# A change to a kernel

A Trainium2 kernel in raw Bass. Each change is traced through the code before it is run; then its result is given, and at the end why.

## The inputs

From the reference program:

~~~python
kernel_name = 'mk_prb_d1_jaxref_r8_3fcf5b'
~~~

The reference program's inputs, by name, type and shape:

~~~text
L0_attn_x: float32 [2, 512, 512]
L0_attn_Wq: float32 [4096, 512]
L0_attn_Wk: float32 [1024, 512]
L0_attn_Wv: float32 [1024, 512]
L0_attn_Wo: float32 [512, 4096]
L0_ffn_router_w: float32 [512, 16]
L0_ffn_router_b: float32 [16]
L0_ffn_router_bias: float32 [16]
L0_ffn_ew1: float32 [16, 512, 128]
L0_ffn_eb1: float32 [16, 128]
L0_ffn_ew2: float32 [16, 512, 128]
L0_ffn_eb2: float32 [16, 128]
L0_ffn_ew3: float32 [16, 128, 512]
L0_ffn_eb3: float32 [16, 512]
L0_ffn_sw1: float32 [512, 256]
L0_ffn_sb1: float32 [256]
L0_ffn_sw2: float32 [512, 256]
L0_ffn_sb2: float32 [256]
L0_ffn_sw3: float32 [256, 512]
L0_ffn_sb3: float32 [512]
~~~

## The kernel

This version passes the check below. Parts that the changes do not touch are left out, as marked.

~~~python
from contextlib import ExitStack
import numpy as np
import concourse.bass as bass
from concourse import mybir
F32 = mybir.dt.float32
F32R = mybir.dt.float32r
BF16 = mybir.dt.bfloat16
ALU = mybir.AluOpType
ACT = mybir.ActivationFunctionType
AX_X = mybir.AxisListType.X
P = 128
B, T, D = 2, 512, 512
TB = T // P
NB = B * TB
HC = D // P
HEADS, KV = 32, 8
G = HEADS // KV
E, GROUPS, TOPG, TOPK = 16, 4, 2, 2
EG = E // GROUPS
SLOTS = E + 2
PAIRS = SLOTS // 2
EPS = 1e-5
BIG = 3.0e38
MASKED = -1.0e38
TR_BANKS, ROUTE_BANK, GATE_BANKS = (5, 6), 7, (4, 5)
LT_BANKS = (3, 4)
UP_BANKS, LIN_BANKS, DOWN_BANKS = (0, 1), (2, 3), (4, 5, 6, 7)
B3_BANKS = UP_BANKS + LIN_BANKS
S_BANKS, PROJ_BANK, OUT_BANK, PT_BANKS, OT_BANK = (0, 1, 2), 3, 4, (5, 6), 7
FIRST_Q_BANKS, FIRST_KV_BANKS, FIRST_KT_BANK = (3, 0, 1, 2), (4, 5), 6
SHARE = [((0, 1), (2, 3)), ((0, 1), (2, 3)), ((0,), (1,), (2,), (3,)), ((0,), (1,), (2,), (3,))]
HALVES = [((0,), (1,)), ((0,), (1,)), ((0, 1), (2, 3)), ((0, 1), (2, 3))]
USES = 12
USE0 = [0, 2, 4, 8]
TRS = 10
TR0 = [0, 1, 3, 6]
Q_SLOT, Q_ORDER = (4, 0, 1, 3), (1, 2, 3, 5)
K_SLOT, K_ORDER, V_SLOT, V_ORDER = 2, 4, 4, 6
def wait_count(eng, sem, value):
    if not isinstance(value, int) or value > 0:
        eng.wait_ge(sem, value)
def count(per_step, g, b, k):
    return (2 * per_step) * g + (per_step * b + k)
def build(nc, x, wq, wk, wv, wo, experts, eb3, router_w, router_b, router_bias,
          q_cos, q_sin, k_rot, out):
    gate_rows = nc.dram_tensor("gate_rows", (E, B * T), F32).ap()
    xt = x.rearrange("(n p) d -> n p d", p=P)
    ot = out.rearrange("(n p) d -> n p d", p=P)
    with ExitStack() as ctx:
        def sb(name, shape, dt=F32, stack=ctx):
            return stack.enter_context(nc.sbuf_tensor(name, shape, dt))
        def sem(name):
            return ctx.enter_context(nc.semaphore(name))
        y = sb("y", [P, NB, D])
        xT_hi = sb("xT_hi", [P, HC, B * T], F32R)
        xT_lo = sb("xT_lo", [P, HC, B * T], F32R)
        ident = sb("ident", [P, P])
        ident16 = sb("ident16", [P, P], BF16)
        causal = sb("causal", [P, P], BF16)
        bank = [ctx.enter_context(nc.psum_tensor(f"bank{i}", [P, 512], F32)) for i in range(8)]
# ... lines 61 to 63 left out
        wkv_hi = sb("wkv_hi", [P, HC, 2, P], F32R)
        wkv_lo = sb("wkv_lo", [P, HC, 2, P], F32R)
# ... lines 66 to 83 left out
        before = sb("before", [P, E, E], stack=early)
# ... lines 85 to 102 left out
        wo_hi = sb("wo_hi", [P, G, D], F32R)
        wo_lo = sb("wo_lo", [P, G, D], F32R)
# ... lines 105 to 112 left out
        ksum = sb("ksum", [P, TB, P])
# ... lines 114 to 116 left out
        oT_hi = sb("oT_hi", [P, 2, G, P], F32R)
        oT_lo = sb("oT_lo", [P, 2, G, P], F32R)
# ... lines 119 to 140 left out
        w_hi_ok, w_split, wo_hi_ok, wo_split = sem("w_hi_ok"), sem("w_split"), sem("wo_hi_ok"), sem("wo_split")
        q_psum, q_turned, q_summed, q_hi_ok, q_split = (sem(n) for n in ("q_psum", "q_turned", "q_summed", "q_hi_ok", "q_split"))
        kv_psum, k_turned, k_summed, v_hi_ok, v_split = (sem(n) for n in ("kv_psum", "k_turned", "k_summed", "v_hi_ok", "v_split"))
        kT_psum, kT_hi_ok, kT_split = sem("kT_psum"), sem("kT_hi_ok"), sem("kT_split")
        s_psum, max_ok, exps_ok, rsum_ok, prob_ok = (sem(n) for n in ("s_psum", "max_ok", "exps_ok", "rsum_ok", "prob_ok"))
        pT_psum, pT_hi_ok, pT_split, pv_done = (sem(n) for n in ("pT_psum", "pT_hi_ok", "pT_split", "pv_done"))
        oT_hi_ok, oT_split, o_psum, o_added = (sem(n) for n in ("oT_hi_ok", "oT_split", "o_psum", "o_added"))
# ... lines 148 to 150 left out
        EXPERTS_DONE = NB
        @block.sync
        def _(sp):
            def load(slot, src):
                sp.dma_start(raw[:, slot, :], src).then_inc(raw_in[slot], 16)
# ... lines 156 to 164 left out
            sp.wait_ge(gT_copied, 1)
            sp.dma_start(gate_rows, gT[0:E, :]).then_inc(gate_stored, 16)
            sp.wait_ge(gate_stored, 16)
            for h in range(3):
                load(Q_SLOT[h], wq[h])
            load(K_SLOT, wk[0])
            load(Q_SLOT[3], wq[3])
            with sp.Fori(1, PAIRS) as q:
                for s in range(2):
                    sp.wait_ge(ew_split, 6 * q + (s - 1))
                    sp.dma_start(eraw[:, s, :], experts[bass.ds(2 * q + s, 1), :, :].rearrange("a p n -> (a p) n"))\
                      .then_inc(eraw_in[s], 16)
                for s in range(2):
                    sp.wait_ge(lin_ok, 4 * q + (s - 1))
                    sp.dma_start(gate[:, s, :], gate_rows[bass.ds(2 * q + (s - 2), 1), :].partition_broadcast(P)
                                 .rearrange("p a t -> p (a t)")).then_inc(gate_in[s], 16)
            sp.wait_ge(w_split, 1)
            load(V_SLOT, wv[0])
            sp.wait_ge(b3_added, EXPERTS_DONE)
# ... lines 184 to 186 left out
            def key_head(g, more):
                def row(t, n):
                    return t[bass.ds(n, 1), :, :].rearrange("a p n -> (a p) n")
                for c, order in enumerate((2, 3, 4, 5)):
                    sp.wait_ge(w_split, 6 * g + order)
                    load(c, row(wo, G * g + c))
                if more:
                    sp.wait_ge(w_split, 6 * g + V_ORDER)
                    load(Q_SLOT[0], row(wq, G * g + G))
                    for h in (1, 2):
                        sp.wait_ge(wo_split, 4 * g + h)
                        load(Q_SLOT[h], row(wq, G * g + (G + h)))
                    sp.wait_ge(wo_split, 4 * g + 3)
                    load(K_SLOT, row(wk, g + 1))
                    sp.wait_ge(wo_split, 4 * g + 4)
                    load(Q_SLOT[3], row(wq, G * g + (G + 3)))
                    sp.wait_ge(w_split, 6 * g + 7)
                    load(V_SLOT, row(wv, g + 1))
            with sp.Fori(0, KV - 1) as g:
                key_head(g, True)
            key_head(KV - 1, False)
            for n in range(NB):
                sp.wait_ge(o_added, 8 * (KV - 1) + n + 1)
                sp.dma_start(ot[n], y[:, n, :]).then_inc(stored, 16)
            sp.wait_ge(stored, 16 * NB)
        @block.gpsimd
        def _(pool):
# ... lines 214 to 249 left out
            def add_q(g, b, h):
                pool.wait_ge(q_turned, count(4, g, b, h + 1))
                wait_count(pool, q_split, count(4, g, b, h))
                nc.gpsimd.tensor_tensor(rot[:, 2, :], rot[:, 0, :], rot[:, 1, :], ALU.add).then_inc(q_summed, 1)
            def add_k(g, b, i):
                pool.wait_ge(k_turned, count(2, g, b, i + 1))
                nc.gpsimd.tensor_tensor(ksum[:, 2 * i:2 * i + 2, :], krot[:, 0], krot[:, 1], ALU.add)\
                    .then_inc(k_summed, 1)
            def split_q(g, h, used):
                wait_count(pool, q_psum, used)
                pool.wait_ge(raw_in[Q_SLOT[h]], 32 * g + 16)
                pool.sem_inc(pool_free, 1)
                split(wq_hi[:, h, :], wq_lo[:, h, :], raw[:, Q_SLOT[h], :], w_hi_ok, w_split, 6 * g + Q_ORDER[h])
            def split_kv(g, kv, used):
                slot, order = ((K_SLOT, K_ORDER), (V_SLOT, V_ORDER))[kv]
                wait_count(pool, kv_psum, used)
                pool.wait_ge(raw_in[slot], 32 * g + (16, 32)[kv])
                pool.sem_inc(pool_free, 1)
                src = raw[:, slot, :].rearrange("p (c o) -> p c o", c=HC)
                split(wkv_hi[:, :, kv, :], wkv_lo[:, :, kv, :], src, w_hi_ok, w_split, 6 * g + order)
            def normalise(g, b, i):
                pool.wait_ge(rsum_ok, count(4, g, b, i + 1))
                pool.sem_inc(pool_free, 1)
                for h in range(G):
                    row = prob[:, i % 2, h, 0:P * (i + 1)]
                    last = nc.gpsimd.tensor_scalar(row, row, rsum[:, G * i + h:G * i + h + 1], 1.0, ALU.mult, ALU.mult)
                last.then_inc(prob_ok, 1)
            split_q(0, 0, 0)
            split_q(0, 1, 0)
            split_q(0, 2, 0)
            split_kv(0, 0, 0)
            split_q(0, 3, 0)
            split_kv(0, 1, 0)
            for i in range(TB):
                add_q(0, 0, i)
                if i < 2:
                    add_k(0, 0, i)
            def step(g, b, more):
                ng, nb = (g, 1) if b == 0 else (g + 1, 0)
                for i in range(TB):
                    if (more or b == 0) and i in (1, 2):
                        add_k(ng, nb, i - 1)
                    normalise(g, b, i)
                    if more or b == 0:
                        add_q(ng, nb, i)
                    if b == 0 and more:
                        split_q(g + 1, i, count(4, g, 1, i + 1)) if i < 3 else None
                        if i == 2:
                            split_kv(g + 1, 0, count(2, g, 1, 2))
                        if i == 3:
                            split_q(g + 1, 3, count(4, g, 1, 4))
                            split_kv(g + 1, 1, count(2, g, 1, 2))
            with pool.Fori(0, KV - 1) as g:
                step(g, 0, True)
                step(g, 1, True)
# ... lines 305 to 307 left out
        def _(act):
            act.wait_ge(var_ready, 1)
            nc.scalar.activation(lnt[:, 1, :], lnt[:, 0, :], ACT.Sqrt).then_inc(std_ready, 1)
            for n in range(B * HC):
# ... lines 312 to 337 left out
            with act.Fori(1, PAIRS) as q:
                pair(q)
            act.wait_ge(b3_added, EXPERTS_DONE)
            def hi_q(g, b, h):
                act.wait_ge(q_summed, count(4, g, b, h + 1))
                nc.scalar.activation(q_hi[:, b, h, :], rot[:, 2, :], ACT.Copy).then_inc(q_hi_ok, 1)
            def hi_v(g, b, i, at=PROJ_BANK):
                act.wait_ge(k_turned, count(2, g, b, i + 1))
                src = bank[at].rearrange("p (n k o) -> p n k o", n=2, k=2)[:, :, 1, :]
                nc.scalar.activation(v_hi[:, b, 2 * i:2 * i + 2, :], src, ACT.Copy).then_inc(v_hi_ok, 1)
            def hi_kT(g, b, at=PROJ_BANK):
                act.wait_ge(kT_psum, count(1, g, b, 1))
                nc.scalar.activation(kT_hi[:, b, :], bank[at][:, :], ACT.Copy).then_inc(kT_hi_ok, 1)
            def exps(g, b, i, m):
                use = USE0[i] + m
                act.wait_ge(max_ok, count(USES, g, b, use + 1))
                for k, h in enumerate(SHARE[i][m]):
                    col = slice(G * i + h, G * i + h + 1)
                    last = nc.scalar.activation(prob[:, i % 2, h, 0:P * (i + 1)],
                                                bank[S_BANKS[use % 3]][:, 256 * k:256 * k + P * (i + 1)], ACT.Exp,
                                                bias=nmax[:, col], accum_out=psum_row[:, col])
                last.then_inc(exps_ok, 1)
            def hi_oT(pg, pb, pi):
                act.wait_ge(pv_done, count(TRS, pg, pb, TR0[pi] + pi + 1))
                wait_count(act, o_psum, count(4, pg, pb, pi - 1))
                nc.scalar.activation(oT_hi[:, pi % 2], bank[OT_BANK].rearrange("p (h t) -> p h t", h=G), ACT.Copy)\
                    .then_inc(oT_hi_ok, 1)
            def hi_pT(g, b, n):
                act.wait_ge(pT_psum, count(TRS, g, b, n + 1))
                wait_count(act, pv_done, count(TRS, g, b, n - 1))
                nc.scalar.activation(pT_hi[:, n % 2, :], bank[PT_BANKS[n % 2]][:, :], ACT.Copy).then_inc(pT_hi_ok, 1)
            for i in range(TB):
                hi_q(0, 0, i)
                if i < 2:
                    hi_v(0, 0, i, FIRST_KV_BANKS[i])
                elif i == 2:
                    hi_kT(0, 0, FIRST_KT_BANK)
            def slot(g, b, i, more, last):
                following = (g, 1) if b == 0 else (g + 1, 0)
                feeds = more or b == 0
                if feeds and i:
                    hi_q(*following, i - 1)
                elif i == 0 and last:
                    hi_q(g, b, TB - 1)
                values = [last[:2] + (TR0[last[2]] + j,) for j in range(last[2] + 1)] if last else []
                turns = [part for half in HALVES[i] for part in half]
                for k in range(TB):
                    if k < len(turns):
                        exps(g, b, i, turns[k])
                    if k == 0 and feeds:
                        if i in (1, 2):
                            hi_v(*following, i - 1)
                        if i == 3:
                            hi_kT(*following)
                    if k < len(values):
                        hi_pT(*values[k])
                if last:
                    hi_oT(*last)
                if b == 0 and i == 0:
                    wait_count(act, o_psum, 8 * g)
                    for c in range(G):
                        act.wait_ge(raw_in[c], 32 * g + 32)
                        nc.scalar.activation(wo_hi[:, c, :], raw[:, c, :], ACT.Copy).then_inc(wo_hi_ok, 1)
            def key_head(g, more, first=False):
                last = None if first else (g - 1, 1, TB - 1)
                for b in range(B):
                    for i in range(TB):
                        slot(g, b, i, more, last)
                        last = (g, b, i)
            key_head(0, True, first=True)
            with act.Fori(1, KV - 1) as g:
                key_head(g, True)
# ... lines 410 to 414 left out
        def _(dve):
# ... lines 416 to 530 left out
                nc.vector.tensor_tensor(y[:, n, :], y[:, n, :], bank[B3_BANKS[n % 4]][:, :], ALU.add)\
                    .then_inc(b3_added, 1)
            dve.wait_ge(tables_in, 48)
            def turn_q(g, b, h, at=PROJ_BANK):
                q = bank[at]
                dve.wait_ge(q_psum, count(4, g, b, h + 1))
                wait_count(dve, q_summed, count(4, g, b, h))
                nc.vector.tensor_tensor(rot[:, 0, :], q[:, :], qc[:, :], ALU.mult)
                nc.vector.tensor_tensor(rot[0:64, 1, :], q[64:128, :], qs[64:128, :], ALU.mult)
                nc.vector.tensor_tensor(rot[64:128, 1, :], q[0:64, :], qs[0:64, :], ALU.mult).then_inc(q_turned, 1)
            def lo_q(g, b, h):
                dve.wait_ge(q_hi_ok, count(4, g, b, h + 1))
                nc.vector.tensor_tensor(q_lo[:, b, h, :], rot[:, 2, :], q_hi[:, b, h, :].bitcast(F32), ALU.subtract)\
                    .then_inc(q_split, 1)
            def turn_k(g, b, i, at=PROJ_BANK):
                k = bank[at].rearrange("p (n k f o) -> p n k f o", n=2, k=2, f=2)[:, :, 0]
                table = kr[:, 2 * i:2 * i + 2]
                one, two = (krot[:, m].rearrange("p n (f o) -> p n f o", f=2) for m in range(2))
                dve.wait_ge(kv_psum, count(2, g, b, i + 1))
                wait_count(dve, k_summed, count(2, g, b, i))
                nc.vector.tensor_tensor(one, k, table[:, :, 0:1, :].broadcast_to([P, 2, 2, 64]), ALU.mult)
                nc.vector.tensor_tensor(two[:, :, 0, :], k[:, :, 1, :], table[:, :, 1, :], ALU.mult)
                nc.vector.tensor_tensor(two[:, :, 1, :], k[:, :, 0, :], table[:, :, 2, :], ALU.mult)\
                    .then_inc(k_turned, 1)
            def lo_v(g, b, i, at=PROJ_BANK):
                src = bank[at].rearrange("p (n k o) -> p n k o", n=2, k=2)[:, :, 1, :]
                dve.wait_ge(v_hi_ok, count(2, g, b, i + 1))
                nc.vector.tensor_tensor(v_lo[:, b, 2 * i:2 * i + 2, :], src, v_hi[:, b, 2 * i:2 * i + 2, :].bitcast(F32),
                                        ALU.subtract).then_inc(v_split, 1)
            def lo_kT(g, b, at=PROJ_BANK):
                dve.wait_ge(kT_hi_ok, count(1, g, b, 1))
                nc.vector.tensor_tensor(kT_lo[:, b, :], bank[at][:, :], kT_hi[:, b, :].bitcast(F32),
                                        ALU.subtract).then_inc(kT_split, 1)
            def maxima(g, b, i, m):
                heads = SHARE[i][m]
                use, k = USE0[i] + m, len(heads)
                s = bank[S_BANKS[use % 3]][:, :].rearrange("p (k s) -> p k s", k=k)[:, :, 0:P * (i + 1)]
                dve.wait_ge(s_psum, count(USES, g, b, use + 1))
                col = G * i + heads[0]
                nc.vector.tensor_reduce(nmax[:, col:col + k], s, AX_X, ALU.max, negate=True).then_inc(max_ok, 1)
            def inverse_sums(g, b, i):
                dve.wait_ge(exps_ok, count(USES, g, b, USE0[i] + len(SHARE[i])))
                nc.vector.reciprocal(rsum[:, G * i:G * i + G], psum_row[:, G * i:G * i + G]).then_inc(rsum_ok, 1)
            def lo_oT(pg, pb, pi):
                dve.wait_ge(oT_hi_ok, count(4, pg, pb, pi + 1))
                nc.vector.tensor_tensor(oT_lo[:, pi % 2], bank[OT_BANK].rearrange("p (h t) -> p h t", h=G),
                                        oT_hi[:, pi % 2].bitcast(F32), ALU.subtract).then_inc(oT_split, 1)
            def add_out(pg, pb, pi):
                dve.wait_ge(o_psum, count(4, pg, pb, pi + 1))
                n = TB * pb + pi
                nc.vector.tensor_tensor(y[:, n, :], y[:, n, :], bank[OUT_BANK][:, :], ALU.add).then_inc(o_added, 1)
            def lo_pT(g, b, n):
                dve.wait_ge(pT_hi_ok, count(TRS, g, b, n + 1))
                nc.vector.tensor_tensor(pT_lo[:, n % 2, :], bank[PT_BANKS[n % 2]][:, :],
                                        pT_hi[:, n % 2, :].bitcast(F32), ALU.subtract).then_inc(pT_split, 1)
            turn_q(0, 0, 0, FIRST_Q_BANKS[0])
            turn_k(0, 0, 0, FIRST_KV_BANKS[0])
            lo_q(0, 0, 0)
            lo_v(0, 0, 0, FIRST_KV_BANKS[0])
            turn_k(0, 0, 1, FIRST_KV_BANKS[1])
            turn_q(0, 0, 1, FIRST_Q_BANKS[1])
            lo_v(0, 0, 1, FIRST_KV_BANKS[1])
            lo_q(0, 0, 1)
            turn_q(0, 0, 2, FIRST_Q_BANKS[2])
            lo_kT(0, 0, FIRST_KT_BANK)
            lo_q(0, 0, 2)
            turn_q(0, 0, 3, FIRST_Q_BANKS[3])
            def slot(g, b, i, more, last):
                following = (g, 1) if b == 0 else (g + 1, 0)
                feeds = more or b == 0
                values = [last[:2] + (TR0[last[2]] + j,) for j in range(last[2] + 1)] if last else []
                parts = [part for half in HALVES[i] for part in half]
                if feeds and i in (1, 2):
                    turn_k(*following, i - 1)
                for k in range(TB):
                    for part in parts[:2] if k == 0 and len(parts) == 4 else parts[k + 1:k + 2] if len(parts) == 4 else parts[k:k + 1]:
                        maxima(g, b, i, part)
                    if k < len(values):
                        lo_pT(*values[k])
                    if k == 0:
                        if i:
                            if feeds:
                                lo_q(*following, i - 1)
                        else:
                            lo_q(g, b, TB - 1)
                        if feeds and i in (1, 2):
                            lo_v(*following, i - 1)
                        if feeds and i == 3:
                            lo_kT(*following)
                inverse_sums(g, b, i)
                if last:
                    lo_oT(*last)
                if feeds:
                    turn_q(*following, i)
                if last:
                    add_out(*last)
                if b == 0 and i == 0:
                    for c in range(G):
                        dve.wait_ge(wo_hi_ok, 4 * g + (c + 1))
                        nc.vector.tensor_tensor(wo_lo[:, c, :], raw[:, c, :], wo_hi[:, c, :].bitcast(F32),
                                                ALU.subtract).then_inc(wo_split, 1)
            def key_head(g, more, first=False):
                last = None if first else (g - 1, 1, TB - 1)
                for b in range(B):
                    for i in range(TB):
                        slot(g, b, i, more, last)
                        last = (g, b, i)
            key_head(0, True, first=True)
            with dve.Fori(1, KV - 1) as g:
                key_head(g, True)
            key_head(KV - 1, False)
            for j in range(TB):
                lo_pT(KV - 1, 1, TR0[TB - 1] + j)
            lo_oT(KV - 1, 1, TB - 1)
            add_out(KV - 1, 1, TB - 1)
        @block.tensor
        def _(pe):
            def product(dst, terms, stop=True):
                for k, (a_hi, a_lo, c_hi, c_lo) in enumerate(terms):
                    nc.tensor.matmul(dst, a_lo, c_hi, start=k == 0, stop=False)
                    nc.tensor.matmul(dst, a_hi, c_lo, start=False, stop=False)
                    last = nc.tensor.matmul(dst, a_hi, c_hi, start=False, stop=stop and k == len(terms) - 1)
                return last
# ... lines 654 to 729 left out
                down(q, 0)
            down(PAIRS - 1, 1)
            output_biases()
            def project_q(g, b, h, c, weights, at=PROJ_BANK):
                span = slice(b * T, (b + 1) * T)
                if c == 0 and weights:
                    pe.wait_ge(w_split, 6 * g + Q_ORDER[h])
                if c == 0 and at == PROJ_BANK:
                    if h == 0:
                        wait_count(pe, q_turned, count(4, g, b, 0))
                    elif h < 3:
                        pe.wait_ge(v_split, count(2, g, b, h))
                    else:
                        pe.wait_ge(kT_split, count(1, g, b, 1))
                q, col = bank[at][:, :], slice(c * P, (c + 1) * P)
                nc.tensor.matmul(q, wq_lo[:, h, col], xT_hi[:, c, span], start=c == 0, stop=False)
                nc.tensor.matmul(q, wq_hi[:, h, col], xT_lo[:, c, span], start=False, stop=False)
                last = nc.tensor.matmul(q, wq_hi[:, h, col], xT_hi[:, c, span], start=False, stop=c == HC - 1)
                if c == HC - 1:
                    last.then_inc(q_psum, 1)
            def project_kv(g, b, i, weights, at=PROJ_BANK):
                if weights:
                    pe.wait_ge(w_split, 6 * g + 6)
                if at == PROJ_BANK:
                    pe.wait_ge(q_turned, count(4, g, b, i + 1))
                for k in range(2):
                    n = TB * b + 2 * i + k
                    cols = slice(n * P, (n + 1) * P)
                    last = product(bank[at][:, k * 2 * P:(k + 1) * 2 * P],
                                   [(xT_hi[:, c, cols], xT_lo[:, c, cols],
                                     wkv_hi[:, c].rearrange("p k o -> p (k o)"),
                                     wkv_lo[:, c].rearrange("p k o -> p (k o)")) for c in range(HC)])
                last.then_inc(kv_psum, 1)
            def transpose_k(g, b, at=PROJ_BANK):
                if at == PROJ_BANK:
                    pe.wait_ge(q_turned, count(4, g, b, 3))
                pe.wait_ge(k_summed, count(2, g, b, 2))
                for k in range(TB):
                    last = nc.tensor.transpose(bank[at][:, k * P:(k + 1) * P], ksum[:, k, :], ident[:, :])
                last.then_inc(kT_psum, 1)
            def scores(g, b, i, half):
                if i == 0:
                    pe.wait_ge(kT_split, count(1, g, b, 1))
                    pe.wait_ge(q_split, count(4, g, b, (2, 4)[half]))
                width = max(256, P * (i + 1))
                cols = slice(i * P, (i + 1) * P)
# ... lines 776 to 787 left out
            def transpose_p(g, b, i, j):
                n = TR0[i] + j
                if j == 0:
                    pe.wait_ge(prob_ok, count(4, g, b, i + 1))
                wait_count(pe, pT_split, count(TRS, g, b, n - 1))
                for h in range(G):
                    last = nc.tensor.transpose(bank[PT_BANKS[n % 2]][:, h * P:(h + 1) * P],
                                               prob[:, i % 2, h, j * P:(j + 1) * P], ident[:, :])
                last.then_inc(pT_psum, 1)
            def values(g, b, i, j):
                n = TR0[i] + j
                pe.wait_ge(pT_split, count(TRS, g, b, n + 1))
                if j == 0:
                    wait_count(pe, oT_split, count(4, g, b, i))
                a_hi, a_lo, c_hi, c_lo = v_hi[:, b, j, :], v_lo[:, b, j, :], pT_hi[:, n % 2, :], pT_lo[:, n % 2, :]
                nc.tensor.matmul(bank[OT_BANK][:, :], a_lo, c_hi, start=j == 0, stop=False)
                nc.tensor.matmul(bank[OT_BANK][:, :], a_hi, c_lo, start=False, stop=False)
                nc.tensor.matmul(bank[OT_BANK][:, :], a_hi, c_hi, start=False, stop=j == i).then_inc(pv_done, 1)
            def project_out(pg, pb, pi, wo_of=None):
                if wo_of is not None:
                    pe.wait_ge(wo_split, 4 * wo_of + 4)
                pe.wait_ge(oT_split, count(4, pg, pb, pi + 1))
                wait_count(pe, o_added, count(4, pg, pb, pi))
                product(bank[OUT_BANK][:, :],
                        [(oT_hi[:, pi % 2, h], oT_lo[:, pi % 2, h], wo_hi[:, h, :], wo_lo[:, h, :])
                         for h in range(G)]).then_inc(o_psum, 1)
            pe.wait_ge(b3_added, EXPERTS_DONE)
            project_kv(0, 0, 0, True, FIRST_KV_BANKS[0])
            for h in range(G):
                if h == 1:
                    project_kv(0, 0, 1, True, FIRST_KV_BANKS[1])
                for c in range(HC):
                    project_q(0, 0, h, c, True, FIRST_Q_BANKS[h])
                if h == 2:
                    transpose_k(0, 0, FIRST_KT_BANK)
            def slot(g, b, i, more, last):
                ng, nb = (g, 1) if b == 0 else (g + 1, 0)
                feeds = more or b == 0
                scores(g, b, i, 0)
                if last:
                    for j in range(min(2, last[2] + 1)):
                        transpose_p(*last, j)
                scores(g, b, i, 1)
                chunks = list(range(HC)) if feeds else []
                if last:
                    for j in range(last[2] + 1):
                        values(*last, j)
                        if j + 2 <= last[2]:
                            transpose_p(*last, j + 2)
                        if chunks and 1 <= j < 3 and last[2] >= 2:
                            project_q(ng, nb, i, chunks.pop(0), b == 1)
                for c in chunks:
                    project_q(ng, nb, i, c, b == 1)
                if last:
                    project_out(*last, wo_of=g if b == 0 and i == 1 else None)
                if feeds:
                    if i < 2:
                        project_kv(ng, nb, i, b == 1)
                    elif i == 2:
                        transpose_k(ng, nb)
            def key_head(g, more, first=False):
                last = None if first else (g - 1, 1, TB - 1)
                for b in range(B):
                    for i in range(TB):
                        slot(g, b, i, more, last)
                        last = (g, b, i)
            key_head(0, True, first=True)
            with pe.Fori(1, KV - 1) as g:
                key_head(g, True)
            key_head(KV - 1, False)
            last = (KV - 1, 1, TB - 1)
            transpose_p(*last, 0)
            transpose_p(*last, 1)
            for j in range(TB):
                values(*last, j)
                if j + 2 < TB:
                    transpose_p(*last, j + 2)
            project_out(*last)
def rotary_tables():
    half = P // 2
    inv = 1.0 / 500000.0 ** (np.arange(0, P, 2, dtype=np.float32) / P)
# ... lines 869 to 881 left out
def kernel(L0_attn_x, L0_attn_Wq, L0_attn_Wk, L0_attn_Wv, L0_attn_Wo, L0_ffn_router_w, L0_ffn_router_b,
# ... lines 883 to 886 left out
    def heads(w, n):
        return np.asarray(w).reshape(n, P, HC, P).transpose(0, 3, 2, 1).reshape(n, P, D)
# ... lines 889 to 916 left out
    args = [nc.dram_tensor(k, a.shape, mybir.dt.from_np(a.dtype), kind="ExternalInput").ap()
            for k, a in arrays.items()]
    result = nc.dram_tensor("result", (B * T, D), F32, kind="ExternalOutput").ap()
# ... lines 920 to 923 left out
~~~

## The check

Each version is built for the chip and then run in the instruction-level simulator with its race detector on. The run must end, and the outputs must be finite and agree with the reference within bounds. A version can fail by a data race, a semaphore race, a deadlock, NaN or inf, wrong values, a read of memory that it has not written, or a refusal by the build. The simulator fills memory that was never written with NaN and refuses most reads of bytes that still belong to an earlier tile. The race detector takes semaphore waits and drains, with what follows from them, as order. Queue order serves between TensorE's matmuls and transposes, except in the row-tile case below; on another engine it does not order a compute instruction's write after an earlier compute instruction's read, whatever the distance. It also counts as data races, when nothing orders them, two engines on one PSUM bank and 32-partition quadrant, reads included; two matmuls from different row tiles of one tiling mode into one bank and quadrant; and two Pool instructions in which different Q7 cores both read or both write the same 16 partitions, the cores being counted from each operand's start partition. A wait on an engine's compute instruction covers its earlier compute instructions. Most reads of SBUF or PSUM bytes last written under another tensor's name are refused, padding included.

## Change 1, to the kernel above

~~~diff
--- before.py
+++ after.py
@@ -34,13 +34,16 @@
 USE0 = [0, 2, 4, 8]
 TRS = 10
 TR0 = [0, 1, 3, 6]
-Q_SLOT, Q_ORDER = (4, 0, 1, 3), (1, 2, 3, 5)
-K_SLOT, K_ORDER, V_SLOT, V_ORDER = 2, 4, 4, 6
+Q_SLOT, Q_ORDER = (4, 0, 1, 3), (1, 2, 4, 6)
+K_SLOT, K_ORDER, V_SLOT, V_ORDER = 2, 3, 4, 5
 def wait_count(eng, sem, value):
     if not isinstance(value, int) or value > 0:
         eng.wait_ge(sem, value)
 def count(per_step, g, b, k):
     return (2 * per_step) * g + (per_step * b + k)
+def block_before(g, b, i, n=1):
+    i -= n
+    return (g, b, i) if i >= 0 else (g, 0, i + TB) if b else (g - 1, 1, i + TB)
 def build(nc, x, wq, wk, wv, wo, experts, eb3, router_w, router_b, router_bias,
           q_cos, q_sin, k_rot, out):
     gate_rows = nc.dram_tensor("gate_rows", (E, B * T), F32).ap()
@@ -165,10 +168,9 @@
             sp.wait_ge(gT_copied, 1)
             sp.dma_start(gate_rows, gT[0:E, :]).then_inc(gate_stored, 16)
             sp.wait_ge(gate_stored, 16)
-            for h in range(3):
+            for h in range(G):
                 load(Q_SLOT[h], wq[h])
             load(K_SLOT, wk[0])
-            load(Q_SLOT[3], wq[3])
             with sp.Fori(1, PAIRS) as q:
                 for s in range(2):
                     sp.wait_ge(ew_split, 6 * q + (s - 1))
@@ -187,20 +189,20 @@
             def key_head(g, more):
                 def row(t, n):
                     return t[bass.ds(n, 1), :, :].rearrange("a p n -> (a p) n")
-                for c, order in enumerate((2, 3, 4, 5)):
+                for c, order in enumerate((Q_ORDER[1], Q_ORDER[2], K_ORDER, Q_ORDER[3])):
                     sp.wait_ge(w_split, 6 * g + order)
                     load(c, row(wo, G * g + c))
                 if more:
                     sp.wait_ge(w_split, 6 * g + V_ORDER)
                     load(Q_SLOT[0], row(wq, G * g + G))
-                    for h in (1, 2):
-                        sp.wait_ge(wo_split, 4 * g + h)
-                        load(Q_SLOT[h], row(wq, G * g + (G + h)))
+                    sp.wait_ge(wo_split, 4 * g + 1)
+                    load(Q_SLOT[1], row(wq, G * g + (G + 1)))
                     sp.wait_ge(wo_split, 4 * g + 3)
+                    load(Q_SLOT[2], row(wq, G * g + (G + 2)))
                     load(K_SLOT, row(wk, g + 1))
                     sp.wait_ge(wo_split, 4 * g + 4)
                     load(Q_SLOT[3], row(wq, G * g + (G + 3)))
-                    sp.wait_ge(w_split, 6 * g + 7)
+                    sp.wait_ge(w_split, 6 * g + (6 + Q_ORDER[0]))
                     load(V_SLOT, row(wv, g + 1))
             with sp.Fori(0, KV - 1) as g:
                 key_head(g, True)
@@ -276,29 +278,38 @@
                 last.then_inc(prob_ok, 1)
             split_q(0, 0, 0)
             split_q(0, 1, 0)
+            split_kv(0, 0, 0)
             split_q(0, 2, 0)
-            split_kv(0, 0, 0)
+            split_kv(0, 1, 0)
             split_q(0, 3, 0)
-            split_kv(0, 1, 0)
-            for i in range(TB):
-                add_q(0, 0, i)
-                if i < 2:
-                    add_k(0, 0, i)
+            add_k(0, 0, 0)
+            add_q(0, 0, 0)
+            add_k(0, 0, 1)
+            add_q(0, 0, 1)
+            add_q(0, 0, 2)
+            add_q(0, 0, 3)
             def step(g, b, more):
                 ng, nb = (g, 1) if b == 0 else (g + 1, 0)
+                feeds = more or b == 0
                 for i in range(TB):
-                    if (more or b == 0) and i in (1, 2):
-                        add_k(ng, nb, i - 1)
+                    if feeds and i:
+                        add_q(ng, nb, i - 1)
                     normalise(g, b, i)
-                    if more or b == 0:
+                    if feeds and i < 2:
+                        add_k(ng, nb, i)
+                    if feeds and i == TB - 1:
                         add_q(ng, nb, i)
-                    if b == 0 and more:
-                        split_q(g + 1, i, count(4, g, 1, i + 1)) if i < 3 else None
-                        if i == 2:
+                    if more:
+                        if (b, i) == (0, 1):
+                            split_q(g + 1, 0, count(4, g, 1, 1))
+                        if (b, i) == (0, 2):
+                            split_q(g + 1, 1, count(4, g, 1, 2))
                             split_kv(g + 1, 0, count(2, g, 1, 2))
-                        if i == 3:
+                        if (b, i) == (0, 3):
+                            split_q(g + 1, 2, count(4, g, 1, 3))
+                            split_kv(g + 1, 1, count(2, g, 1, 2))
+                        if (b, i) == (1, 0):
                             split_q(g + 1, 3, count(4, g, 1, 4))
-                            split_kv(g + 1, 1, count(2, g, 1, 2))
             with pool.Fori(0, KV - 1) as g:
                 step(g, 0, True)
                 step(g, 1, True)
@@ -343,6 +354,8 @@
                 nc.scalar.activation(q_hi[:, b, h, :], rot[:, 2, :], ACT.Copy).then_inc(q_hi_ok, 1)
             def hi_v(g, b, i, at=PROJ_BANK):
                 act.wait_ge(k_turned, count(2, g, b, i + 1))
+                if i == 0:
+                    wait_count(act, pv_done, count(TRS, g, b, TR0[TB - 1] + 2 - 2 * TRS))
                 src = bank[at].rearrange("p (n k o) -> p n k o", n=2, k=2)[:, :, 1, :]
                 nc.scalar.activation(v_hi[:, b, 2 * i:2 * i + 2, :], src, ACT.Copy).then_inc(v_hi_ok, 1)
             def hi_kT(g, b, at=PROJ_BANK):
@@ -366,44 +379,44 @@
                 act.wait_ge(pT_psum, count(TRS, g, b, n + 1))
                 wait_count(act, pv_done, count(TRS, g, b, n - 1))
                 nc.scalar.activation(pT_hi[:, n % 2, :], bank[PT_BANKS[n % 2]][:, :], ACT.Copy).then_inc(pT_hi_ok, 1)
-            for i in range(TB):
-                hi_q(0, 0, i)
-                if i < 2:
-                    hi_v(0, 0, i, FIRST_KV_BANKS[i])
-                elif i == 2:
-                    hi_kT(0, 0, FIRST_KT_BANK)
-            def slot(g, b, i, more, last):
+            hi_v(0, 0, 0, FIRST_KV_BANKS[0])
+            hi_q(0, 0, 0)
+            hi_v(0, 0, 1, FIRST_KV_BANKS[1])
+            hi_q(0, 0, 1)
+            hi_kT(0, 0, FIRST_KT_BANK)
+            hi_q(0, 0, 2)
+            hi_q(0, 0, 3)
+            def slot(g, b, i, more, begun):
                 following = (g, 1) if b == 0 else (g + 1, 0)
                 feeds = more or b == 0
+                last = block_before(g, b, i)
+                values = [last[:2] + (TR0[last[2]] + j,) for j in range(last[2] + 1)] if begun else []
+                if i == 0 and begun:
+                    hi_q(g, b, TB - 1)
+                for part in HALVES[i][0]:
+                    exps(g, b, i, part)
+                for v in values[:2]:
+                    hi_pT(*v)
+                for part in HALVES[i][1]:
+                    exps(g, b, i, part)
                 if feeds and i:
                     hi_q(*following, i - 1)
-                elif i == 0 and last:
-                    hi_q(g, b, TB - 1)
-                values = [last[:2] + (TR0[last[2]] + j,) for j in range(last[2] + 1)] if last else []
-                turns = [part for half in HALVES[i] for part in half]
-                for k in range(TB):
-                    if k < len(turns):
-                        exps(g, b, i, turns[k])
-                    if k == 0 and feeds:
-                        if i in (1, 2):
-                            hi_v(*following, i - 1)
-                        if i == 3:
-                            hi_kT(*following)
-                    if k < len(values):
-                        hi_pT(*values[k])
-                if last:
+                for v in values[2:]:
+                    hi_pT(*v)
+                if feeds and i < 2:
+                    hi_v(*following, i)
+                if feeds and i == 2:
+                    hi_kT(*following)
+                if begun:
                     hi_oT(*last)
-                if b == 0 and i == 0:
+                if b == 0 and i == 1:
                     wait_count(act, o_psum, 8 * g)
                     for c in range(G):
                         act.wait_ge(raw_in[c], 32 * g + 32)
                         nc.scalar.activation(wo_hi[:, c, :], raw[:, c, :], ACT.Copy).then_inc(wo_hi_ok, 1)
             def key_head(g, more, first=False):
-                last = None if first else (g - 1, 1, TB - 1)
-                for b in range(B):
-                    for i in range(TB):
-                        slot(g, b, i, more, last)
-                        last = (g, b, i)
+                for n in range(B * TB):
+                    slot(g, n // TB, n % TB, more, n > 0 or not first)
             key_head(0, True, first=True)
             with act.Fori(1, KV - 1) as g:
                 key_head(g, True)
@@ -531,11 +544,12 @@
                 nc.vector.tensor_tensor(y[:, n, :], y[:, n, :], bank[B3_BANKS[n % 4]][:, :], ALU.add)\
                     .then_inc(b3_added, 1)
             dve.wait_ge(tables_in, 48)
-            def turn_q(g, b, h, at=PROJ_BANK):
+            def turn_q(g, b, h, at=PROJ_BANK, between=lambda: None):
                 q = bank[at]
                 dve.wait_ge(q_psum, count(4, g, b, h + 1))
                 wait_count(dve, q_summed, count(4, g, b, h))
                 nc.vector.tensor_tensor(rot[:, 0, :], q[:, :], qc[:, :], ALU.mult)
+                between()
                 nc.vector.tensor_tensor(rot[0:64, 1, :], q[64:128, :], qs[64:128, :], ALU.mult)
                 nc.vector.tensor_tensor(rot[64:128, 1, :], q[0:64, :], qs[0:64, :], ALU.mult).then_inc(q_turned, 1)
             def lo_q(g, b, h):
@@ -583,11 +597,11 @@
                 dve.wait_ge(pT_hi_ok, count(TRS, g, b, n + 1))
                 nc.vector.tensor_tensor(pT_lo[:, n % 2, :], bank[PT_BANKS[n % 2]][:, :],
                                         pT_hi[:, n % 2, :].bitcast(F32), ALU.subtract).then_inc(pT_split, 1)
+            turn_k(0, 0, 0, FIRST_KV_BANKS[0])
             turn_q(0, 0, 0, FIRST_Q_BANKS[0])
-            turn_k(0, 0, 0, FIRST_KV_BANKS[0])
-            lo_q(0, 0, 0)
             lo_v(0, 0, 0, FIRST_KV_BANKS[0])
             turn_k(0, 0, 1, FIRST_KV_BANKS[1])
+            lo_q(0, 0, 0)
             turn_q(0, 0, 1, FIRST_Q_BANKS[1])
             lo_v(0, 0, 1, FIRST_KV_BANKS[1])
             lo_q(0, 0, 1)
@@ -595,52 +609,60 @@
             lo_kT(0, 0, FIRST_KT_BANK)
             lo_q(0, 0, 2)
             turn_q(0, 0, 3, FIRST_Q_BANKS[3])
-            def slot(g, b, i, more, last):
+            lo_q(0, 0, 3)
+            def slot(g, b, i, more, begun, begun2):
                 following = (g, 1) if b == 0 else (g + 1, 0)
                 feeds = more or b == 0
-                values = [last[:2] + (TR0[last[2]] + j,) for j in range(last[2] + 1)] if last else []
-                parts = [part for half in HALVES[i] for part in half]
-                if feeds and i in (1, 2):
-                    turn_k(*following, i - 1)
-                for k in range(TB):
-                    for part in parts[:2] if k == 0 and len(parts) == 4 else parts[k + 1:k + 2] if len(parts) == 4 else parts[k:k + 1]:
-                        maxima(g, b, i, part)
-                    if k < len(values):
-                        lo_pT(*values[k])
-                    if k == 0:
-                        if i:
-                            if feeds:
-                                lo_q(*following, i - 1)
-                        else:
-                            lo_q(g, b, TB - 1)
-                        if feeds and i in (1, 2):
-                            lo_v(*following, i - 1)
-                        if feeds and i == 3:
-                            lo_kT(*following)
+                last = block_before(g, b, i)
+                values = [last[:2] + (TR0[last[2]] + j,) for j in range(last[2] + 1)] if begun else []
+                ahead = list(HALVES[i][0])
+                if feeds and i:
+                    if i == 1:
+                        turn_q(*following, i - 1)
+                    else:
+                        turn_q(*following, i - 1, between=lambda: maxima(g, b, i, ahead.pop(0)))
+                if i == 0 and begun:
+                    lo_q(g, b, TB - 1)
+                for part in ahead:
+                    maxima(g, b, i, part)
+                for v in values[:2]:
+                    lo_pT(*v)
+                for part in HALVES[i][1]:
+                    maxima(g, b, i, part)
+                if feeds and i:
+                    lo_q(*following, i - 1)
+                for v in values[2:3]:
+                    lo_pT(*v)
+                if feeds and i < 2:
+                    turn_k(*following, i)
+                for v in values[3:]:
+                    lo_pT(*v)
                 inverse_sums(g, b, i)
-                if last:
+                if feeds and i < 2:
+                    lo_v(*following, i)
+                if feeds and i == 2:
+                    lo_kT(*following)
+                if begun:
                     lo_oT(*last)
-                if feeds:
+                if feeds and i == 3:
                     turn_q(*following, i)
-                if last:
-                    add_out(*last)
-                if b == 0 and i == 0:
+                if begun2:
+                    add_out(*block_before(g, b, i, 2))
+                if b == 0 and i == 1:
                     for c in range(G):
                         dve.wait_ge(wo_hi_ok, 4 * g + (c + 1))
                         nc.vector.tensor_tensor(wo_lo[:, c, :], raw[:, c, :], wo_hi[:, c, :].bitcast(F32),
                                                 ALU.subtract).then_inc(wo_split, 1)
             def key_head(g, more, first=False):
-                last = None if first else (g - 1, 1, TB - 1)
-                for b in range(B):
-                    for i in range(TB):
-                        slot(g, b, i, more, last)
-                        last = (g, b, i)
+                for n in range(B * TB):
+                    slot(g, n // TB, n % TB, more, n > 0 or not first, n > 1 or not first)
             key_head(0, True, first=True)
             with dve.Fori(1, KV - 1) as g:
                 key_head(g, True)
             key_head(KV - 1, False)
             for j in range(TB):
                 lo_pT(KV - 1, 1, TR0[TB - 1] + j)
+            add_out(KV - 1, 1, TB - 2)
             lo_oT(KV - 1, 1, TB - 1)
             add_out(KV - 1, 1, TB - 1)
         @block.tensor
@@ -735,34 +757,34 @@
                 if c == 0 and weights:
                     pe.wait_ge(w_split, 6 * g + Q_ORDER[h])
                 if c == 0 and at == PROJ_BANK:
-                    if h == 0:
-                        wait_count(pe, q_turned, count(4, g, b, 0))
-                    elif h < 3:
-                        pe.wait_ge(v_split, count(2, g, b, h))
+                    if h < 2:
+                        pe.wait_ge(v_split, count(2, g, b, h + 1))
+                    elif h == 2:
+                        pe.wait_ge(kT_split, count(1, g, b, 1))
                     else:
-                        pe.wait_ge(kT_split, count(1, g, b, 1))
+                        pe.wait_ge(q_turned, count(4, g, b, 3))
                 q, col = bank[at][:, :], slice(c * P, (c + 1) * P)
                 nc.tensor.matmul(q, wq_lo[:, h, col], xT_hi[:, c, span], start=c == 0, stop=False)
                 nc.tensor.matmul(q, wq_hi[:, h, col], xT_lo[:, c, span], start=False, stop=False)
                 last = nc.tensor.matmul(q, wq_hi[:, h, col], xT_hi[:, c, span], start=False, stop=c == HC - 1)
                 if c == HC - 1:
                     last.then_inc(q_psum, 1)
-            def project_kv(g, b, i, weights, at=PROJ_BANK):
-                if weights:
-                    pe.wait_ge(w_split, 6 * g + 6)
-                if at == PROJ_BANK:
-                    pe.wait_ge(q_turned, count(4, g, b, i + 1))
-                for k in range(2):
-                    n = TB * b + 2 * i + k
-                    cols = slice(n * P, (n + 1) * P)
-                    last = product(bank[at][:, k * 2 * P:(k + 1) * 2 * P],
-                                   [(xT_hi[:, c, cols], xT_lo[:, c, cols],
-                                     wkv_hi[:, c].rearrange("p k o -> p (k o)"),
-                                     wkv_lo[:, c].rearrange("p k o -> p (k o)")) for c in range(HC)])
-                last.then_inc(kv_psum, 1)
+            def project_kv(g, b, i, k, weights, at=PROJ_BANK):
+                if weights and k == 0:
+                    pe.wait_ge(w_split, 6 * g + V_ORDER)
+                if at == PROJ_BANK and k == 0:
+                    pe.wait_ge(q_turned, count(4, g, b, i))
+                n = TB * b + 2 * i + k
+                cols = slice(n * P, (n + 1) * P)
+                last = product(bank[at][:, k * 2 * P:(k + 1) * 2 * P],
+                               [(xT_hi[:, c, cols], xT_lo[:, c, cols],
+                                 wkv_hi[:, c].rearrange("p k o -> p (k o)"),
+                                 wkv_lo[:, c].rearrange("p k o -> p (k o)")) for c in range(HC)])
+                if k == 1:
+                    last.then_inc(kv_psum, 1)
             def transpose_k(g, b, at=PROJ_BANK):
                 if at == PROJ_BANK:
-                    pe.wait_ge(q_turned, count(4, g, b, 3))
+                    pe.wait_ge(q_turned, count(4, g, b, 2))
                 pe.wait_ge(k_summed, count(2, g, b, 2))
                 for k in range(TB):
                     last = nc.tensor.transpose(bank[at][:, k * P:(k + 1) * P], ksum[:, k, :], ident[:, :])
@@ -803,54 +825,59 @@
                 nc.tensor.matmul(bank[OT_BANK][:, :], a_lo, c_hi, start=j == 0, stop=False)
                 nc.tensor.matmul(bank[OT_BANK][:, :], a_hi, c_lo, start=False, stop=False)
                 nc.tensor.matmul(bank[OT_BANK][:, :], a_hi, c_hi, start=False, stop=j == i).then_inc(pv_done, 1)
-            def project_out(pg, pb, pi, wo_of=None):
-                if wo_of is not None:
-                    pe.wait_ge(wo_split, 4 * wo_of + 4)
-                pe.wait_ge(oT_split, count(4, pg, pb, pi + 1))
-                wait_count(pe, o_added, count(4, pg, pb, pi))
-                product(bank[OUT_BANK][:, :],
-                        [(oT_hi[:, pi % 2, h], oT_lo[:, pi % 2, h], wo_hi[:, h, :], wo_lo[:, h, :])
-                         for h in range(G)]).then_inc(o_psum, 1)
+            def project_out(pg, pb, pi, h, wo_of=None):
+                if h == 0:
+                    if wo_of is not None:
+                        pe.wait_ge(wo_split, 4 * wo_of + 4)
+                    pe.wait_ge(oT_split, count(4, pg, pb, pi + 1))
+                    wait_count(pe, o_added, count(4, pg, pb, pi))
+                dst, k = bank[OUT_BANK][:, :], pi % 2
+                nc.tensor.matmul(dst, oT_lo[:, k, h], wo_hi[:, h, :], start=h == 0, stop=False)
+                nc.tensor.matmul(dst, oT_hi[:, k, h], wo_lo[:, h, :], start=False, stop=False)
+                last = nc.tensor.matmul(dst, oT_hi[:, k, h], wo_hi[:, h, :], start=False, stop=h == G - 1)
+                if h == G - 1:
+                    last.then_inc(o_psum, 1)
             pe.wait_ge(b3_added, EXPERTS_DONE)
-            project_kv(0, 0, 0, True, FIRST_KV_BANKS[0])
+            project_kv(0, 0, 0, 0, True, FIRST_KV_BANKS[0])
+            project_kv(0, 0, 0, 1, True, FIRST_KV_BANKS[0])
             for h in range(G):
                 if h == 1:
-                    project_kv(0, 0, 1, True, FIRST_KV_BANKS[1])
+                    project_kv(0, 0, 1, 0, True, FIRST_KV_BANKS[1])
+                    project_kv(0, 0, 1, 1, True, FIRST_KV_BANKS[1])
                 for c in range(HC):
                     project_q(0, 0, h, c, True, FIRST_Q_BANKS[h])
                 if h == 2:
                     transpose_k(0, 0, FIRST_KT_BANK)
-            def slot(g, b, i, more, last):
+            def slot(g, b, i, more, begun, begun2):
                 ng, nb = (g, 1) if b == 0 else (g + 1, 0)
-                feeds = more or b == 0
+                last, last2 = block_before(g, b, i), block_before(g, b, i, 2)
+                steps_q, steps_kv, steps_out = [], [], []
+                if more or b == 0:
+                    steps_q = [lambda c=c: project_q(ng, nb, i, c, b == 1) for c in range(HC)]
+                    if i < 2:
+                        steps_kv = [lambda k=k: project_kv(ng, nb, i, k, b == 1) for k in range(2)]
+                    elif i == 2:
+                        steps_kv = [lambda: transpose_k(ng, nb)]
+                if begun2:
+                    wo_of = g if b == 0 and i == 2 else None
+                    steps_out = [lambda h=h: project_out(*last2, h, wo_of) for h in range(G)]
+                fill = steps_q + steps_out if i == TB - 1 else steps_kv + steps_out + steps_q
                 scores(g, b, i, 0)
-                if last:
-                    for j in range(min(2, last[2] + 1)):
-                        transpose_p(*last, j)
+                n = last[2] + 1 if begun else 0
+                for j in range(min(2, n)):
+                    transpose_p(*last, j)
                 scores(g, b, i, 1)
-                chunks = list(range(HC)) if feeds else []
-                if last:
-                    for j in range(last[2] + 1):
-                        values(*last, j)
-                        if j + 2 <= last[2]:
-                            transpose_p(*last, j + 2)
-                        if chunks and 1 <= j < 3 and last[2] >= 2:
-                            project_q(ng, nb, i, chunks.pop(0), b == 1)
-                for c in chunks:
-                    project_q(ng, nb, i, c, b == 1)
-                if last:
-                    project_out(*last, wo_of=g if b == 0 and i == 1 else None)
-                if feeds:
-                    if i < 2:
-                        project_kv(ng, nb, i, b == 1)
-                    elif i == 2:
-                        transpose_k(ng, nb)
+                for j in range(n):
+                    if fill:
+                        fill.pop(0)()
+                    values(*last, j)
+                    if j + 2 < n:
+                        transpose_p(*last, j + 2)
+                for work in fill:
+                    work()
             def key_head(g, more, first=False):
-                last = None if first else (g - 1, 1, TB - 1)
-                for b in range(B):
-                    for i in range(TB):
-                        slot(g, b, i, more, last)
-                        last = (g, b, i)
+                for n in range(B * TB):
+                    slot(g, n // TB, n % TB, more, n > 0 or not first, n > 1 or not first)
             key_head(0, True, first=True)
             with pe.Fori(1, KV - 1) as g:
                 key_head(g, True)
@@ -859,10 +886,12 @@
             transpose_p(*last, 0)
             transpose_p(*last, 1)
             for j in range(TB):
+                project_out(KV - 1, 1, TB - 2, j)
                 values(*last, j)
                 if j + 2 < TB:
                     transpose_p(*last, j + 2)
-            project_out(*last)
+            for h in range(G):
+                project_out(*last, h)
 def rotary_tables():
     half = P // 2
     inv = 1.0 / 500000.0 ** (np.arange(0, P, 2, dtype=np.float32) / P)
~~~

### Trace

1. Hunks in diff order.
 - Constants: Q_ORDER, K_ORDER and V_ORDER renumber `w_split` ranks. `block_before` steps back n blocks.
 - SP: initial weight loads reordered, and key_head waits rewritten over `w_split` and `wo_split` for `raw` slots 0 to 4.
 - Pool: prologue split and add order, `step` reordered (`rot`, `krot`, `ksum`, wq/wkv splits).
 - ACT: `hi_v` gains a `pv_done` wait, the prologue is reordered, `slot` is rewritten, and the wo split moves to i == 1.
 - DVE: `turn_q` gets `between`, the prologue is reordered, `slot` is rewritten, and add_out runs two blocks late.
 - PE: project_q waits change; project_kv is split by k; transpose_k waits for one turn fewer; project_out is split by h and runs two blocks late; `slot` uses a fill list; the tail follows.

2. Do the ranks agree with Pool's order? The prologue issues q0, q1, k, q2, v, q3, and the orders are 1, 2, 3, 4, 5, 6. In `step` the order is (0,1): q0; (0,2): q1, k; (0,3): q2, v; (1,0): q3. The same ranks result for g+1. Closed.

3. Can SP overwrite a live `raw` slot? wo rows 0 to 3 wait for ranks 2, 4, 3, 6. Those are the splits of slots 0 (q1), 1 (q2), 2 (k), 3 (q3). Slot 4 takes wq of g+1 after V_ORDER = 5, and wv after 6g+7. Slots 1 and 2 are reloaded after `wo_split` 4g+3, which is the third wo row. Slot 0 needs 4g+1 and slot 3 needs 4g+4. The reloads of slots 0 to 3 are covered by the DVE subtraction, which itself follows the ACT read through `wo_hi_ok`; slot 4 and the wo rows are covered by Pool's splits through `w_split`. Closed.

4. PE's PROJ_BANK sequence in steady state, bank 3: kv0, q0, kv1, q1, kT, q2, q3.
 - kv0 waits `q_turned` count(4, g, b, 0), which is the last q3 turned.
 - q0 waits `v_split` 1 of that batch, kv1 waits `q_turned` 1, and q1 waits `v_split` 2.
 - kT waits `q_turned` 2, q2 waits `kT_split`, and q3 waits `q_turned` 3.
 Each write follows the last reader of the preceding contents, for lo_v follows hi_v and turn_k. Bank reuse in the steady state is closed.

5. The prologue passes bank numbers of its own. Which of those equal PROJ_BANK? `FIRST_Q_BANKS, FIRST_KV_BANKS, FIRST_KT_BANK = (3, 0, 1, 2), (4, 5), 6`, and PROJ_BANK is 3. So `project_q(0, 0, 0, 0, True, FIRST_Q_BANKS[0])` has at == 3, and the guard `if c == 0 and at == PROJ_BANK` is true for h = 0 there. Before the change that branch was `wait_count(pe, q_turned, count(4, g, b, 0))`, whose value is 0 at g = 0, b = 0, so nothing was waited for. Now it is `pe.wait_ge(v_split, count(2, g, b, h + 1))`, with count(2, 0, 0, 1) = 1. The wait is real.

6. Who can raise `v_split` to 1? Only `lo_v` carries `.then_inc(v_split, 1)` in the printed lines, and the first call is lo_v(0, 0, 0) on DVE. The new DVE prologue reads:
 - `turn_k(0, 0, 0, FIRST_KV_BANKS[0])`
 - `turn_q(0, 0, 0, FIRST_Q_BANKS[0])`
 - `lo_v(0, 0, 0, FIRST_KV_BANKS[0])`
 turn_q comes second, and it begins with `dve.wait_ge(q_psum, count(4, g, b, h + 1))`, here `q_psum` >= 1.

7. Who raises `q_psum` to 1? project_q with c == HC - 1 on the third matmul, for h = 0 first. On PE, program order is project_kv(0,0,0,0), project_kv(0,0,0,1), then project_q(0,0,0,c=0). The last of these stands at `v_split` >= 1 before any matmul of the head. The c = 3 instruction that would increment `q_psum` lies behind it.

8. Could another engine break the cycle? ACT's first call is hi_v(0,0,0): `k_turned` 1 comes from turn_k, which needs `kv_psum` 1, and PE does give that. Its added wait is count(20-per-key-head) with TR0[3] + 2 - 20 = -12 at g = b = 0, so wait_count skips it. ACT posts `v_hi_ok` = 1, then waits in hi_q for `q_summed`. Pool does add_k(0,0,0), then add_q waits `q_turned` 1. SP does not touch these counts. DVE is an in-order stream and cannot pass turn_q to reach lo_v, although lo_v's own wait is satisfied. So PE waits for DVE's lo_v, DVE waits for PE's q0. The cycle is closed on every schedule.

9. The Trainium skill page "Debugging Trainium Hangs" lists an unsatisfiable set of dependencies or semaphore waits as a cause of kernel-level hangs. This is that case: neither wait depends on data or on timing.

10. Remaining places, briefly. hi_oT waits `o_psum` of pi - 1, meaning the block two earlier on the same oT half. PE finishes that block's project_out one slot before, so the two-block delay fits two halves. ACT's wo split at (g,0,1) waits `o_psum` 8g, which PE's slot (g,0,1) produces by project_out(g-1,1,3). That needs `oT_split` and `o_added` from DVE slot (g,0,0), which come earlier. `wo_of` at i == 2 then guards the first project_out of the new wo. No second cycle appears there.

11. `between` runs maxima after the first rot write. maxima writes `nmax` and reads S_BANKS only, while the turned q lives in bank 3, so no buffer is shared. Its `s_psum` wait is met by PE scores half 0 of the same slot, which stands before that slot's fill work. The interior of `scores` is partly left out and is not judged.

12. No access race precedes the stall: the expert phase is unchanged in the printed lines, and the prologue's first kv product is read in order by turn_k and hi_v. The one certain fault is the prologue's first q head, where bank 3 counts as PROJ_BANK and so takes a wait meant for the steady state. The forecast is that the run stops at the start of attention, with PE at `v_split` >= 1 and DVE at `q_psum` >= 1.

Verdict before the run: it deadlocks (chance of passing: 2 in 100).

### Result

The version deadlocked.

~~~text
DeadlockException: Deadlock detected!
simulate(): machine quiescent with 58 timeline(s) still parked — deadlock:
  core 0 I-1723: parked on SemWait { wait: SyncWait { sync_type: semaphore, id: 156, ant_name: Some("q_psum"), wait_mode: sem_ge_imm, wait_value: Some(1), wait_reg: None }, receive_overhead_ns: 7 }
  core 0 I-3098: parked on SemWait { wait: SyncWait { sync_type: semaphore, id: 165, ant_name: Some("v_split"), wait_mode: sem_ge_imm, wait_value: Some(1), wait_reg: None }, receive_overhead_ns: 29 }
[cut]
~~~

## Trying a fix

Steps 5 to 8 found this fault. In the message, `v_split` >= 1 is PE's new wait before the first head, taken because `FIRST_Q_BANKS[0]` equals `PROJ_BANK`; `q_psum` >= 1 is DVE's `turn_q`, standing before `lo_v`. The rest of the 58-entry list is cut.

~~~diff
--- before.py
+++ after.py
@@ -753,9 +753,9 @@
             down(PAIRS - 1, 1)
             output_biases()
-            def project_q(g, b, h, c, weights, at=PROJ_BANK):
+            def project_q(g, b, h, c, weights, at=None):
                 span = slice(b * T, (b + 1) * T)
                 if c == 0 and weights:
                     pe.wait_ge(w_split, 6 * g + Q_ORDER[h])
-                if c == 0 and at == PROJ_BANK:
+                if c == 0 and at is None:
                     if h < 2:
                         pe.wait_ge(v_split, count(2, g, b, h + 1))
@@ -764,5 +764,5 @@
                     else:
                         pe.wait_ge(q_turned, count(4, g, b, 3))
-                q, col = bank[at][:, :], slice(c * P, (c + 1) * P)
+                q, col = bank[PROJ_BANK if at is None else at][:, :], slice(c * P, (c + 1) * P)
                 nc.tensor.matmul(q, wq_lo[:, h, col], xT_hi[:, c, span], start=c == 0, stop=False)
                 nc.tensor.matmul(q, wq_hi[:, h, col], xT_lo[:, c, span], start=False, stop=False)
~~~

All four prologue heads pass a bank, so none takes the steady-state wait; later calls omit it and keep theirs. Bank 3 still follows PE's `b3_added` wait, as before the change. `project_kv` and `transpose_k` use banks 4, 5 and 6 in the prologue, so they lack this slip. The remaining risk is a fault the early stall hid, in the reordered slots or around left-out lines; the recounted bank, `raw` and `v_hi` waits show none. Chance of passing: 86 in 100.

The patched version passed the check.

The pass confirms that the prologue wait was the fault and that nothing behind it fails this check; the patched version was not run on a chip. The patch cures the deadlock: it drops a wait meant only for the steady state and gives up no overlap and no part of the change. `project_kv` and `transpose_k` still compare `at` with `PROJ_BANK`; banks 4, 5 and 6 keep that harmless, so mending them is optional.

## Why change 1 failed

The deciding rule: each queue meets its waits in order, so a wait must not depend, directly or through another queue, on work queued behind it. Before the change, the value 0 made `wait_count` emit nothing. Bank 3 needs no further wait there, since q0 is its first user after `b3_added`. A chip would hang too; the Trainium skill's page on debugging hangs lists unsatisfiable semaphore waits as a cause.

The trace in hindsight. Step 5 decided it, by comparing `FIRST_Q_BANKS[0]` with `PROJ_BANK` and seeing a skipped wait become a real one; steps 6 to 8 close the cycle, and these four hold. Step 11 rests partly on `scores`, where the `s_psum` increment is left out. The failing run did not reach the later checks of steps 4 and 10; the patched version's pass shows no fault of the checked kinds there in the simulator.

To carry over. When a wait under a guard such as `at == PROJ_BANK` is replaced, evaluate it for every call that passes that value explicitly, prologue calls included; a count that used to be 0 and was skipped may become a real wait on work queued behind it.
